# A change to a kernel

A Trainium2 kernel in Tile for eight cores. Each change is traced through the code before it is run; then its result is given, and at the end why.

## The inputs

From the reference program:

~~~python
kernel_name = 'mk_early_fusion_d1_tok_img1024_r4_171921'
~~~

The reference program's inputs, by name, type and shape, before any split over the cores:

~~~text
x: bfloat16 [16, 3, 112, 112]
txt: bfloat16 [16, 77, 256]
L0_tok_W: bfloat16 [256, 768]
L0_tok_b: bfloat16 [256]
L0_attn_W_attn: bfloat16 [3072, 256]
L0_attn_b_attn: bfloat16 [3072]
L0_attn_W_proj: bfloat16 [256, 1024]
L0_attn_b_proj: bfloat16 [256]
L0_ffn_in_proj_w: bfloat16 [4, 768, 256]
L0_ffn_in_proj_b: bfloat16 [4, 768]
L0_ffn_out_proj_w: bfloat16 [4, 256, 256]
L0_ffn_out_proj_b: bfloat16 [4, 256]
L0_ffn_ln1_w: bfloat16 [4, 256]
L0_ffn_ln1_b: bfloat16 [4, 256]
L0_ffn_lin1_w: bfloat16 [4, 1024, 256]
L0_ffn_lin1_b: bfloat16 [4, 1024]
L0_ffn_lin2_w: bfloat16 [4, 256, 1024]
L0_ffn_lin2_b: bfloat16 [4, 256]
L0_ffn_ln2_w: bfloat16 [4, 256]
L0_ffn_ln2_b: bfloat16 [4, 256]
L0_ffn_gate_w: bfloat16 [4, 256]
L0_ffn_gate_b: bfloat16 [4]
~~~

## The kernel

This version passes the check below. Parts that the changes do not touch are left out, as marked.

~~~python
from concourse import mybir
import concourse.bass as bass
from concourse.replica_groups import PhysicalAddress, get_dma_mask_from_physical, logical_to_physical_core_id
BF = mybir.dt.bfloat16
F32 = mybir.dt.float32
U32 = mybir.dt.uint32
ACT = mybir.ActivationFunctionType
OP = mybir.AluOpType
ET = mybir.EngineType
T = 126
EPS = 1e-5
GROUP = [list(range(8))]
PAIRS = ("core_a", "core_b")
ALL8 = PAIRS + ("hbm",)
def input_shard_spec():
    return {
        "x": (ALL8, None, None, None),
        "txt": (ALL8, None, None),
        "L0_attn_W_proj": (None, ALL8),
        "L0_ffn_in_proj_w": (PAIRS, "hbm", None),
        "L0_ffn_out_proj_w": (PAIRS, None, "hbm"),
        "L0_ffn_lin1_w": (PAIRS, "hbm", None),
        "L0_ffn_lin2_w": (PAIRS, None, "hbm"),
    }
PHASE = 8.52
PRIO = {
    "late": 4.44, "warm": 3040, "idle": 5547, "image": 1.52, "text": 1.74, "wtA": 3.37, "wtC": 1.17, "wtB": 4.89,
    "wa0": -4.37, "wa1": 11.62, "wa2": -4.92, "wa3": -2.17, "tables": -6.38, "sa": 4.65, "si": 11.59, "sl1": 6.65,
    "sl2": 3.6, "mask0": 2.71, "mask1": 0.77, "qk0": 2.57, "qk1": 7.49, "qk2": 7.98, "qk3": 0.51, "qk4": 5.75,
    "qk5": 8.25, "qk6": 7.45, "qk7": 3.11, "v00": 9.52, "v01": 9.81, "v10": 11.0, "v11": 16.28, "guard": 16.2,
    "s00": 4.85, "s01": 3.65, "s10": 8.03, "s11": 11.62, "e0a": 7.78, "e0b": 7.15, "e0c": 7.05, "e0d": 11.61,
    "e1a": 10.81, "e1b": 10.9, "e1c": 2.42, "e1d": 11.19, "e2a": 11.49, "e2b": 10.61, "e2c": 10.78, "e2d": 12.64,
    "e3a": 11.05, "e3b": 11.19, "e3c": 11.19, "e3d": 15.14, "attn0": 8.08, "proj0": 12.57, "x2T0": 6.04, "gate0": 7.86,
    "gw0": 7.34, "h20": -4.52, "acc0": 3.02, "attn1": 13.6, "proj1": 4.39, "x2T1": 1.71, "gate1": 1.82, "gw1": 6.64,
    "h21": 6.38, "acc1": 7.36, "hi": 6.32,
}
def idle(t, cols=0, fixed=True):
    c = Cost(t)
    c.cols = cols
    c.fixed = fixed
    return c
class Event:
    def __init__(self, t=None):
        self.t = t
def O(**c):
    return ("op", list(c.items()), False)
def N(**c):
    return ("op", list(c.items()), True)
class Cost(float):
    cols = None
    fixed = False
def pe(cols, n=1, dyn=0):
    c = Cost(max(cols / 1950.0, n * 0.03, dyn * 0.107))
    c.cols = cols
    return c
class Proc:
    def __init__(self, gen, prio, t):
        self.gen, self.prio, self.ready, self.pend, self.eng, self.req = gen, prio, t, t, None, None
class Sched:
    def __init__(self, banks, filler):
        self.t = {e: 0.0 for e in "PAVG"}
        self.t["P"] = 0.8
        self.filler = filler
        self.recent = []
        self.ticks = {}
        self.lead = 0
        self.warm = False
        self.free = [(0.0, i) for i in range(banks)]
        self.granted, self.held = [], {}
        self.procs = []
    def add(self, gen, prio=0, t=0.0):
        p = Proc(gen, prio, t)
        self.procs.append(p)
        self.step(p, None)
    def step(self, p, val):
        while True:
            try:
                r = p.gen.send(val)
            except StopIteration:
                self.procs.remove(p)
                return
            val = None
            if r[0] == "free":
                self.free += [(max(p.ready, p.pend), x if isinstance(x, int) else self.held.pop(id(x))) for x in r[1:]]
                self.free.sort()
            elif r[0] == "prio":
                p.prio = r[1]
            elif r[0] == "delay":
                p.ready += r[1]
            elif r[0] == "join":
                p.ready = max(p.ready, p.pend)
            elif r[0] == "set":
                r[1].t = max(p.ready, p.pend)
            elif r[0] == "add":
                self.add(r[1], p.prio if len(r) < 3 else r[2], max(p.ready, p.pend))
            else:
                p.req = r
                return
    def start(self, p):
        r = p.req
        if r[0] == "wait":
            return None if r[1].t is None else (max(p.ready, r[1].t), 0, None)
        if r[0] == "bank":
            return None if len(self.free) < r[1] else (max(p.ready, self.free[r[1] - 1][0]), 0, None)
        best = None
        for e, c in r[1]:
            lat = 0.0 if p.eng is None else 0.25 if p.eng == "P" and e != "P" else 0.02 if p.eng == e == "P" else 0.14
            s = max(self.t[e], p.ready + lat)
            if best is None or s + c < best[0] + best[1]:
                best = (s, c, e)
        return best
    def tick(self, t):
        return int((t + PHASE) / 3.413)
    def hot(self, t):
        return self.ticks.get(self.tick(t) - 1, 0) >= 3060
    def count(self, t, cols):
        k = self.tick(t)
        self.ticks[k] = self.ticks.get(k, 0) + cols
    def fill(self):
        t = self.t["P"]
        self.filler()
        self.recent.append((t, 512))
        self.count(t, 512)
        self.t["P"] = t + (0.27 if self.hot(t) else 0.43)
    def run(self):
        for _ in range(self.lead):
            self.fill()
        while self.procs:
            cand = [(self.start(p), p) for p in self.procs]
            cand = [(s, p) for s, p in cand if s is not None]
            assert cand, "nothing can run"
            lo = min(s[0] for s, _ in cand)
            s, p = min((x for x in cand if x[0][0] <= lo + 0.06), key=lambda x: (x[1].prio, x[0][0]))
            if s[1]:
                s, p = min((x for x in cand if x[0][1] and x[0][2] == s[2] and x[0][0] < s[0] + 0.5 * s[1]
                            and (x[1] is p or x[1].prio < p.prio - 0.3)), key=lambda x: (x[1].prio, x[0][0]))
            r = p.req
            if r[0] == "wait":
                p.ready = s[0]
                self.step(p, None)
            elif r[0] == "bank":
                p.ready = max(p.ready, self.free[r[1] - 1][0])
                self.granted = [x[1] for x in self.free[:r[1]]]
                del self.free[:r[1]]
                self.step(p, None)
            else:
                if s[2] == "P":
                    while s[0] - self.t["P"] > 0.3:
                        self.recent = [x for x in self.recent if x[0] > self.t["P"] - 3.4]
                        if sum(x[1] for x in self.recent) < PRIO["idle"]:
                            self.fill()
                        else:
                            self.t["P"] += 0.1
                    self.recent = [x for x in self.recent if x[0] > self.t["P"] - 3.4]
                    if self.warm and sum(x[1] for x in self.recent) < PRIO["warm"]:
                        self.fill()
                        s = (max(s[0], self.t["P"]), s[1], s[2])
                    c = getattr(s[1], "cols", None)
                    cols = s[1] * 1200 if c is None else c
                    self.recent.append((s[0], cols))
                    self.count(s[0], cols)
                    if not self.hot(s[0]) and isinstance(s[1], Cost) and not s[1].fixed:
                        s = (s[0], s[1] * 1.62, s[2])
                end = s[0] + s[1]
                self.t[s[2]] = end
                p.eng = s[2]
                if r[2]:
                    p.pend = max(p.pend, end)
                else:
                    p.ready = end
                self.step(p, s[2])
class K:
    def __init__(self, tc, ins, outs):
        self.tc, self.nc, self.ins, self.out = tc, tc.nc, ins, outs[0]
    def loads(self):
        nc, sb, ins = self.nc, self.sb, self.ins
        sp, ac = nc.sync.dma_start, nc.scalar.dma_start
        self.xA = xA = sb.tile([42, 16, 112], BF, name="xA")
        sp(out=xA[:], in_=ins["x"].rearrange("b c (g p) w -> (b c g) p w", p=16))
        self.wtok = wtok = sb.tile([128, 2, 768], BF, name="wtok")
        ac(out=wtok[:], in_=ins["L0_tok_W"].rearrange("(c p) k -> p c k", p=128))
        self.raw = raw = sb.tile([128, 16, 256], BF, name="raw")
        wv = ins["L0_attn_W_attn"].rearrange("(s m p) d -> p s m d", s=3, p=128)
        rv = raw[:].rearrange("p (s m) d -> p s m d", s=2)
        rows = self.rows1
        sp(out=self.tokb[0:1], in_=ins["L0_tok_b"].rearrange("(a d) -> a d", a=1))
        self.txt = txt = sb.tile([77, 2, 256], BF, name="txt")
        sp(out=txt[:], in_=ins["txt"].rearrange("b t d -> t b d"))
        sp(out=rv[:, 0, 0:2, :], in_=wv[:, 0, 0:2, :])
        ac(out=rv[:, 1, 0:2, :], in_=wv[:, 1, 0:2, :])
        sp(out=self.bt[0:16], in_=ins["L0_attn_b_attn"].rearrange("(m p) -> m p", p=128)[0:16])
        sp(out=rv[:, 0, 2:8, :], in_=wv[:, 0, 2:8, :])
        ac(out=rv[:, 1, 2:8, :], in_=wv[:, 1, 2:8, :])
        sa = sb.tile([128, 4, 128], BF, name="sh_a")
        sp(out=sa[:, 2:4, :], in_=ins["L0_attn_W_proj"].rearrange("(o p) d -> p o d", p=128))
        pid = nc.sync.partition_id()
        sp(out=sa[:, 0:2, :].rearrange("p k d -> p (k d)"), in_=ins["L0_attn_W_attn"][bass.ds(pid * 128 + 2048, 128), :])
        sp(out=rows[0:1, 512:1536], in_=ins["L0_attn_b_attn"].rearrange("(a d) -> a d", a=1)[:, 2048:3072])
        si = sb.tile([128, 8, 128], BF, name="sh_i")
        sp(out=si[:, 0:6, :].rearrange("p (o k) d -> p o (k d)", k=2),
           in_=ins["L0_ffn_in_proj_w"].rearrange("e (o p) d -> p (e o) d", p=128))
        sp(out=si[:, 6:8, :], in_=ins["L0_ffn_out_proj_w"].rearrange("e (o p) d -> p (e o) d", p=128))
        s1 = sb.tile([128, 8, 128], BF, name="sh_1")
        sp(out=s1[:].rearrange("p (o k) d -> p o (k d)", k=2),
           in_=ins["L0_ffn_lin1_w"].rearrange("e (o p) d -> p (e o) d", p=128))
        s2 = sb.tile([128, 8, 128], BF, name="sh_2")
        sp(out=s2[:].rearrange("p (o k) d -> p o (k d)", k=4),
           in_=ins["L0_ffn_lin2_w"].rearrange("e (o p) d -> p (e o) d", p=128))
        self.sh = [sa, si, s1, s2]
        sp(out=rows[0:1, 256:512], in_=ins["L0_attn_b_proj"].rearrange("(a d) -> a d", a=1))
        self.gw = gw = sb.tile([4, 256], BF, name="gw")
        sp(out=gw[:], in_=ins["L0_ffn_gate_w"][:, :])
        self.gb = gb = sb.tile([1, 4], BF, name="gb")
        sp(out=gb[:], in_=ins["L0_ffn_gate_b"].rearrange("(a e) -> a e", a=1))
    def late(self):
        nc, ins = self.nc, self.ins
        sp = nc.sync.dma_start
# ... lines 218 to 230 left out
    def consts(self):
        nc, sb = self.nc, self.sb
        g, v = nc.gpsimd, nc.vector
        def tile(shape, dt, name):
            t = sb.tile(shape, dt, name=name)
            setattr(self, name, t)
            return t
        def sel(t, pattern, op, fill, base, cm):
            g.affine_select(out=t, in_=t, pattern=pattern, compare_op=op, fill=fill, base=base, channel_multiplier=cm)
# ... lines 240 to 290 left out
        tmp = sb.tile([128, 4, 2], F32, name="partmp")
# ... lines 292 to 300 left out
        self.res = [sb.tile([128, 256], BF, name=f"res{b}") for b in range(2)]
# ... lines 302 to 313 left out
        tile([128, 4, 1024], BF, "wa")
        tile([128, 8, 512], BF, "wa2")
        tile([128, 8], F32, "gT")
        tile([1, 4], F32, "gbf")
    def mm(self, shape=(128, 512), dt=F32):
        bank = self.S.granted.pop(0)
        t = self.ps.tile(list(shape), dt, name="mm", tag=f"mm{bank}")
        self.S.held[id(t)] = bank
        self.keepalive.append(t)
        return t
    def cp(self, e, out, in_):
        if e == "A":
            self.nc.scalar.copy(out=out, in_=in_)
        elif e == "V":
            self.nc.vector.tensor_copy(out=out, in_=in_)
        else:
            self.nc.gpsimd.tensor_copy(out=out, in_=in_)
    def mul(self, *a, **k):
        self.nc.tensor.matmul(*a, **k)
    def tr(self, out, in_):
        n = in_.partition_size()
        self.nc.tensor.transpose(out, in_, self.idb[0:n, 0:n])
    def sel(self, r, n):
        return self.idb[:, r:r + n].unsqueeze(2).to_broadcast([128, n, T])
    def wblock(self, blocks, out, ev):
        n = len(blocks)
        yield ("bank", 1)
        pt = self.mm((128, 1024), BF)
        for i in range(0, n, 4):
            yield O(P=pe(128, 1) * min(4, n - i))
            for j in range(i, min(n, i + 4)):
                self.tr(pt[:, j * 128:j * 128 + 128], blocks[j])
        e = yield O(V=0.6 * n / 8, A=0.9 * n / 8)
        self.cp(e, out, pt[:, 0:n * 128])
        yield ("free", pt)
        yield ("set", ev)
    def share(self, idx, order, name):
# ... lines 351 to 353 left out
        every = self.wa2 if name == "a" else self.sb.tile([128, 8, n], BF, name=f"w_{name}")
# ... lines 355 to 366 left out
    def image(self):
        nc, sb = self.nc, self.sb
        yield ("wait", self.dma["x"])
        xB = sb.tile([42, 2, 7, 128], BF, name="xB")
        for h, e, lo, hi in ((0, "A", 0, 5), (1, "V", 0, 7), (0, "V", 5, 7)):
            yield N(**{e: (0.12 if e == "A" else 0.077) * (hi - lo) + 0.03})
            self.cp(e, xB[:, h, lo:hi].rearrange("j w (p i) -> j w p i", i=16),
                    self.xA[:, h * 8:h * 8 + 8, lo * 16:hi * 16].rearrange("j p (w i) -> j w p i", i=16))
        yield ("join",)
        yield ("add", self.late(), PRIO["late"])
        yield ("bank", 2)
        px = [self.mm((128, 7, 42), BF) for _ in range(2)]
# ... lines 379 to 397 left out
        xn = sb.tile([98, 256], BF, name="xni")
        yield from self.norm(ph[:], xn[:])
        self.hi = sb.tile([98, 256], BF, name="hi")
        def keep():
            yield O(A=0.28)
            nc.scalar.copy(out=self.hi[:], in_=ph[:])
            yield ("free", ph)
        yield ("add", keep(), PRIO["hi"])
        yield ("bank", 1)
        pt = self.mm((128, 2, 98), BF)
# ... lines 408 to 414 left out
    def text(self):
        nc, sb, w = self.nc, self.sb, self.work
        yield ("wait", self.dma["txt"])
        mv = w.tile([77, 2, 2], F32, name="mvt", bufs=1)
        for b in range(2):
            st = w.tile([T, 6], F32, name="st")
# ... lines 421 to 424 left out
        rs = w.tile([77, 2], F32, name="rst", bufs=1)
# ... lines 426 to 429 left out
        xn = sb.tile([77, 2, 256], BF, name="xnt")
# ... lines 431 to 444 left out
    def stats(self, src, cost=0.34):
        nc, w = self.nc, self.work
        n = src.partition_size()
        st = w.tile([T, 6], F32, name="st")
        yield O(V=cost)
        nc.vector.bn_stats(out=st[0:n], in_=src)
        mv = w.tile([T, 2], F32, name="mv")
        yield O(V=0.08)
        nc.vector.bn_aggr(out=mv[0:n], in_=st[0:n])
        rs = w.tile([T, 1], F32, name="rs")
# ... lines 455 to 459 left out
    def norm(self, src, dst):
        mv, rs = yield from self.stats(src)
        yield O(V=0.45)
        self.nc.vector.tensor_scalar(out=dst, in0=src, scalar1=mv[:, 0:1], scalar2=rs, op0=OP.subtract, op1=OP.mult)
    def tables(self):
        nc = self.nc
        yield ("wait", self.dma["g"])
# ... lines 467 to 496 left out
    def values(self, b, half):
# ... lines 498 to 504 left out
        for k in range(2):
            self.mul(pv[:], lhsT=self.hT[:, k, b, :], rhs=self.wa2[:, half * 4:half * 4 + 4, k * 128:k * 128 + 128],
                     start=False, stop=(k == 1))
        e = yield O(V=0.6, A=0.48)
# ... lines 509 to 511 left out
    def mask(self, b):
        nc, sb, w = self.nc, self.sb, self.work
        yield ("wait", self.ev["qk0"])
        yield ("bank", 1)
        pb = self.mm((T, 2, T))
        yield O(P=0.2)
        self.mul(pb[:, 0, :], lhsT=self.qk_[0:64, 0, 0, b, :], rhs=self.qk_[0:64, 0, 1, b, :], start=True, stop=True)
        s0 = w.tile([T, T], F32, name="s0", bufs=2)
# ... lines 520 to 524 left out
        wk = w.tile([T, T], F32, name="wk", bufs=2)
        yield O(V=0.2)
        nc.vector.scalar_tensor_tensor(out=wk[:], in0=ff, scalar=-1.0, in1=self.neg[:], op0=OP.mult, op1=OP.add)
        ec = w.tile([T, T], F32, name="ec", bufs=2)
        yield N(A=0.3)
        nc.scalar.activation(out=ec[:], in_=ff, func=ACT.Exp, scale=-1.0)
        nff = sb.tile([T, T], F32, name=f"nff{b}")
# ... lines 532 to 535 left out
        m8 = w.tile([T, 8], F32, name="m8", bufs=2)
# ... lines 537 to 541 left out
        keep = sb.tile([T, T], F32, name=f"keep{b}")
        yield O(V=0.2)
        nc.vector.scalar_tensor_tensor(out=keep[:], in0=wk[:], scalar=-2e38, in1=self.dg[:], op0=OP.is_lt, op1=OP.max)
        m = w.tile([T, T], BF, name="m", bufs=2)
# ... lines 546 to 552 left out
        mT = self.mT[b] = sb.tile([T, T], BF, name=f"mT{b}")
# ... lines 554 to 557 left out
    def scores(self, b, g):
# ... lines 559 to 570 left out
        s = [self.mm((T, 4, T)) for _ in range(2)]
        yield O(P=idle(0.55, 504, False))
        for c in range(4):
            for r in range(2):
# ... lines 575 to 590 left out
    def safe_p(self, out, qk, scale, bias):
# ... lines 592 to 599 left out
        t = w.tile([T, 4, T], F32, name="sf_t", bufs=1)
        mx = w.tile([T, 4], F32, name="sf_m", bufs=1)
# ... lines 602 to 610 left out
        p = w.tile([T, 4, T], BF, name="sf_p", bufs=1)
# ... lines 612 to 619 left out
    def attn(self, b):
        nc, w = self.nc, self.work
        pT = self.pT[b]
        yn = w.tile([T, 16, 64], BF, name="yn", tag="f")
# ... lines 624 to 626 left out
        def scale(h0, n, py):
            rz = self.rz[:, b * 16 + h0:b * 16 + h0 + n]
            yield O(V=0.09)
            nc.vector.reciprocal(out=rz, in_=py[:, :, 64])
            yield O(V=0.34)
            nc.vector.tensor_tensor(out=yn[:, h0:h0 + n, :], in0=py[:, :, 0:64],
                                    in1=rz.unsqueeze(2).to_broadcast([T, n, 64]), op=OP.mult)
            yield ("free", py)
            yield ("set", done[h0 // 4])
# ... lines 636 to 649 left out
        yT = w.tile([128, 8, T], BF, name="yT", tag="f")
# ... lines 651 to 655 left out
        self.mul(po[:], lhsT=self.shift[:], rhs=self.txt[:, b, :], start=False, stop=False)
        self.mul(po[:], lhsT=self.shI[:, b, :], rhs=self.hi[:], start=False, stop=False)
        yield O(P=pe(1024))
        for c in range(8):
# ... lines 660 to 665 left out
        for c in range(8):
            if c % 4 == 0:
                yield O(P=pe(4 * 256))
            self.mul(po[:], lhsT=yT[:, c, :], rhs=self.wa2[:, c, 256:512], start=False, stop=(c == 7))
        yield ("set", self.ev[f"po{b}"])
        h2 = self.h2[:, b, :]
        kept = Event()
        def keep():
            yield O(A=0.28)
            nc.scalar.copy(out=h2, in_=po[:])
            yield ("set", kept)
            yield ("set", self.ev[f"h2{b}"])
        yield ("add", keep(), PRIO[f"h2{b}"])
        st = w.tile([T, 6], F32, name="st")
        yield O(V=0.34)
        nc.vector.bn_stats(out=st[:], in_=po[:])
        mv = w.tile([T, 2], F32, name="mv")
        yield O(V=0.08)
        nc.vector.bn_aggr(out=mv[:], in_=st[:])
        nm = w.tile([T, 1], F32, name="nm", bufs=2)
        yield N(V=0.08)
        nc.vector.tensor_scalar(out=nm[:], in0=mv[:, 0:1], scalar1=-1.0, scalar2=None, op0=OP.mult)
        rs = w.tile([T, 1], F32, name="rs")
# ... lines 689 to 694 left out
        xb = w.tile([T, 256], BF, name="xb", bufs=2)
# ... lines 696 to 708 left out
    def gate(self, b, nm, rs, kept):
# ... lines 710 to 712 left out
        ps = self.mm((128, 16))
        yield O(P=idle(0.6))
        for k in range(2):
            self.mul(ps[:, k:k + 1], lhsT=self.h2[:, b, k * 128:k * 128 + 128], rhs=rs[:], start=True, stop=False)
            self.mul(ps[:, k:k + 1], lhsT=nm[:].to_broadcast([T, 128]), rhs=rs[:], start=False, stop=True)
        xm = w.tile([128, 2], F32, name="xm", bufs=2)
        yield O(V=0.08)
        nc.vector.tensor_scalar(out=xm[:], in0=ps[:, 0:2], scalar1=1.0 / T, scalar2=None, op0=OP.mult)
        yield O(P=idle(0.4))
        for k in range(2):
            self.mul(ps[0:1, 4:8], lhsT=xm[:, k:k + 1], rhs=self.gT[:, k * 4:k * 4 + 4], start=(k == 0), stop=(k == 1))
        lg = w.tile([1, 8], F32, name="lg", bufs=2)
        nc.gpsimd.memset(lg[:, 4:8], -1e30)
        yield O(V=0.08)
        nc.vector.tensor_tensor(out=lg[:, 0:4], in0=ps[0:1, 4:8], in1=self.gbf[:], op=OP.add)
        mx = w.tile([1, 8], F32, name="mx", bufs=2)
        ix = self.ix[b]
        yield O(V=0.16)
        nc.vector.max_with_indices(out_max=mx[:], out_indices=ix[:], in_=lg[:])
        yield ("add", self.gatew(b, mx, ps), PRIO[f"gw{b}"])
        self.S.warm = not self.safe
        yield O(P=idle(1.9))
        self.exp_of[b] = [nc.values_load(ix[0:1, s:s + 1], engines=[ET.PE], min_val=0, max_val=3,
                                         skip_runtime_bounds_check_because="index of the largest of four") for s in range(2)]
        yield ("set", self.ev[f"e{b}"])
        offs = [nc.values_load(ix[0:1, s:s + 1], engines=[ET.SP], min_val=0, max_val=3,
                               skip_runtime_bounds_check_because="index of the largest of four") * 2048 for s in range(2)]
        for s in range(2):
            for i, src in enumerate((self.wl1, self.wl2)):
                nc.sync.dma_start(out=self.own[b * 2 + s][:, i * 2048:i * 2048 + 2048], in_=src[:, bass.ds(offs[s], 2048)])
            yield ("set", self.ev[f"w{b * 2 + s}"])
    def gatew(self, b, mx, ps):
        nc, sb, w = self.nc, self.sb, self.work
        ng = w.tile([1, 1], F32, name="ng", bufs=2)
        yield O(V=0.08)
        nc.vector.tensor_scalar(out=ng[:], in0=mx[:, 0:1], scalar1=-1.0, scalar2=None, op0=OP.mult)
        ge = w.tile([1, 4], F32, name="ge", bufs=2)
        gs = w.tile([1, 1], F32, name="gs", bufs=2)
        yield O(A=0.3)
        nc.scalar.activation(out=ge[:], in_=mx[:, 0:4], func=ACT.Exp, bias=ng[:], accum_out=gs[:])
        yield O(V=0.08)
        nc.vector.reciprocal(out=gs[:], in_=gs[:])
        yield O(V=0.14)
        nc.vector.tensor_scalar(out=ge[:, 0:2], in0=ge[:, 0:2], scalar1=gs[:], scalar2=None, op0=OP.mult)
        yield O(P=idle(0.45))
        self.mul(ps[:, 8:10], lhsT=self.onesf[:], rhs=ge[:, 0:2], start=True, stop=True)
        gv = self.gv[b]
        yield O(V=0.08)
        nc.vector.tensor_copy(out=gv[:], in_=ps[:, 8:10])
        yield ("free", ps)
        gl = w.tile([128, 2, T], BF, name="gl", bufs=2)
        for s in range(2):
            yield O(V=0.2)
            nc.vector.tensor_scalar(out=gl[:, s, :], in0=self.esel[:, 3, :], scalar1=gv[:, s:s + 1], scalar2=None, op0=OP.mult)
        yield ("wait", self.ev[f"e{b}"])
        yield ("prio", PRIO[f"acc{b}"])
        yield ("bank", 1)
        pa = self.mm((T, 256))
        yield O(P=0.45)
        for s in range(2):
            self.mul(pa[:], lhsT=gl[:, s, :], rhs=self.erows[:, bass.ds(self.exp_of[b][s] * 256, 256)], start=(s == 0), stop=(s == 1))
        yield ("wait", self.ev[f"h2{b}"])
        yield O(V=0.38)
        nc.vector.tensor_tensor(out=self.acc[:, b, :], in0=pa[:], in1=self.h2[:, b, :], op=OP.add)
        yield ("free", pa)
        yield ("set", self.ev[f"acc{b}"])
    def expert(self, b, slot):
        nc, sb, w = self.nc, self.sb, self.work
        yield ("wait", self.ev[f"x2T{b}"])
        yield ("wait", self.ev[f"e{b}"])
        rank = b * 2 + slot
        e = self.exp_of[b][slot]
        base = e * 2048
        xT = self.x2T[:, b]
        tab = self.etab[:].rearrange("p e f -> p (e f)")[:, bass.ds(e * 128, 128)]
        row = self.erows[:, bass.ds(e * 256, 256)]
        yield ("bank", 2)
        pq = self.mm((128, 512))
        pk = self.mm((128, 512))
        pqv = pq[:, 0:2 * T].rearrange("p (c t) -> p c t", c=2)
        pkv = pk[:, 0:2 * T].rearrange("p (c t) -> p c t", c=2)
        def proj(dst, m):
            for k in range(2):
                o = m // 3 * 1024 + k * 384 + m % 3 * 128
                self.mul(dst, lhsT=self.wi[:, bass.ds(base + o, 128)], rhs=xT[:, k, :], start=(m >= 2 and k == 0), stop=(k == 1),
                         skip_group_check=True)
        yield O(P=pe(504, 4, 4))
        for m in (2, 3):
            proj(pkv[:, m - 2, :], m)
        yield O(P=pe(756, 5, 5))
        self.mul(pqv, lhsT=tab, rhs=self.sel(0, 2), start=True, stop=True)
        for m in (0, 1):
            proj(pqv[:, m, :], m)
        self.mul(pq[:, 256:268], lhsT=tab, rhs=self.idb[:, 8:20], start=True, stop=True)
        qm = w.tile([128, 2, 2, T], BF, name="qm")
        kT = w.tile([128, 2, T], BF, name="kf")
        nw = self.nw[b * 2 + slot] = w.tile([128, 12], F32, name="nw")
        yield ("add", self.keys(b, slot, kT, pk, pkv, row, base))
        eng = yield O(A=0.72, V=0.78)
        for p in range(2):
            if eng == "A":
                nc.scalar.activation(out=qm[:, p], in_=pqv, func=ACT.Identity, scale=self.par[:, p:p + 1])
            else:
                nc.vector.tensor_scalar(out=qm[:, p], in0=pqv, scalar1=self.par[:, p:p + 1], scalar2=None, op0=OP.mult)
        yield ("wait", self.ev[f"k{b * 2 + slot}"])
        def cols():
            yield O(**{eng: 0.1})
            self.cp(eng, nw[:], pq[:, 256:268])
            yield ("free", pq)
        yield ("add", cols())
        yield ("prio", PRIO[f"e{rank}b"])
        pT = w.tile([T, 4, 4, T], BF, name="pT")
        for half in range(2):
            if self.safe:
                for r in (half * 2, half * 2 + 1):
                    rr = slice(r * 32, r * 32 + 32)
                    yield from self.safe_p(pT[:, r], [(qm[rr, i % 2, i // 2, :], kT[rr, i // 2, :]) for i in range(4)], 0.25, None)
                yield ("set", self.ev[f"f{b * 2 + slot}{half}"])
                continue
            yield ("bank", 2)
            s = [self.mm((T, 4, T)) for _ in range(2)]
            yield O(P=idle(0.36, 252, False))
            for c in range(2):
                for r in range(2):
                    rr = slice((half * 2 + r) * 32, (half * 2 + r) * 32 + 32)
                    self.mul(s[r][:, c * 2:c * 2 + 2, :], lhsT=kT[rr, c, :], rhs=qm[rr, :, c, :], start=True, stop=True)
            yield ("add", self.exps(pT, half, s, b * 2 + slot))
        for half in range(2):
            yield ("wait", self.ev[f"f{b * 2 + slot}{half}"])
        yield ("wait", self.ev[f"fv{b * 2 + slot}"])
        yield ("prio", PRIO[f"e{rank}c"])
        v = self.vF[:, b * 2 + slot]
        yield ("bank", 1)
        po = self.mm((T, 16, 17))
        yield O(P=idle(1.0, 272, False))
        for r in range(4):
            for c in range(2):
                for p in range(2):
                    h = c * 8 + r * 2 + p
                    self.mul(po[:, h, :], lhsT=pT[:, r, c * 2 + p, :], rhs=v[:, h, :], start=True, stop=True)
        i0 = 32 + (b * 2 + slot) * 16
        rz = self.rz[:, i0:i0 + 16]
        yield O(V=0.1)
        nc.vector.reciprocal(out=rz, in_=po[:, :, 16])
        yield ("set", self.ev[f"z{b * 2 + slot}"])
        on = w.tile([T, 16, 16], BF, name="on")
        yield O(V=0.36)
        nc.vector.tensor_tensor(out=on[:], in0=po[:, :, 0:16], in1=rz.unsqueeze(2).to_broadcast([T, 16, 16]), op=OP.mult)
        yield ("free", po)
        yield ("bank", 1)
        pt = self.mm((128, 2, T), BF)
        onf = on[:].rearrange("q h d -> q (h d)")
        yield O(P=0.25)
        for k in range(2):
            self.tr(pt[:, k, :], onf[:, k * 128:k * 128 + 128])
        oT = w.tile([128, 2, T], BF, name="oT")
        eng = yield O(A=0.27, V=0.25)
        self.cp(eng, oT[:], pt[:])
        yield ("free", pt)
        yield ("bank", 1)
        pr = self.mm((T, 256))
        yield O(P=pe(1024, 5, 3))
        self.mul(pr[:], lhsT=self.esel[:, 0, :], rhs=row, start=True, stop=False)
        for k in range(2):
            self.mul(pr[:, k * 128:k * 128 + 128], lhsT=xT[:, k, :], rhs=self.idb[:], start=False, stop=False)
        for k in range(2):
            self.mul(pr[:], lhsT=oT[:, k, :], rhs=self.wi[:, bass.ds(base + k * 1024 + 768, 256)], start=False, stop=(k == 1))
        yield ("set", self.ev[f"o{b * 2 + slot}"])
        n1 = w.tile([T, 256], BF, name="n1")
        yield from self.norm(pr[:], n1[:])
        yield ("free", pr)
        yield ("bank", 1)
        pt = self.mm((128, 512), BF)
        p1 = pt[:, 0:2 * T].rearrange("p (k t) -> p k t", k=2)
        yield O(P=0.25)
        for k in range(2):
            self.tr(p1[:, k, :], n1[:, k * 128:k * 128 + 128])
        x1 = w.tile([128, 2, T], BF, name="x1")
        nw = self.nw[b * 2 + slot]
        eng = yield O(V=0.52, A=0.69)
        for k in range(2):
            if eng == "A":
                nc.scalar.activation(out=x1[:, k, :], in_=p1[:, k, :], func=ACT.Identity, scale=nw[:, 8 + k:9 + k],
                                     bias=nw[:, 10 + k:11 + k])
            else:
                nc.vector.tensor_scalar(out=x1[:, k, :], in0=p1[:, k, :], scalar1=nw[:, 8 + k:9 + k], scalar2=nw[:, 10 + k:11 + k],
                                        op0=OP.mult, op1=OP.add)
        yield ("free", pt)
        yield ("prio", PRIO[f"e{rank}d"])
        lw = w.tile([T, 256], F32, name="lw", bufs=3)
        yield ("add", self.lnw(lw, row, b, slot))
        f = w.tile([128, 8, T], BF, name="f")
        own = self.own[b * 2 + slot]
        yield ("wait", self.ev[f"w{b * 2 + slot}"])
        for half in range(2):
            yield ("bank", 1)
            pf = self.mm((128, 4, T))
            for j in range(4):
                yield O(P=pe(2 * T, 2))
                for k in range(2):
                    o = half * 1024 + k * 512 + j * 128
                    self.mul(pf[:, j, :], lhsT=own[:, o:o + 128], rhs=x1[:, k, :], start=(k == 0), stop=(k == 1))
            yield ("add", self.relu(f, half, pf, b * 2 + slot))
        yield ("bank", 1)
        p2 = self.mm((T, 256))
        yield O(P=pe(512, 3, 1))
        self.mul(p2[:], lhsT=self.esel[:, 1, :], rhs=row, start=True, stop=False)
        for k in range(2):
            self.mul(p2[:, k * 128:k * 128 + 128], lhsT=x1[:, k, :], rhs=self.idb[:], start=False, stop=False)
        for half in range(2):
            yield ("wait", self.ev[f"r{b * 2 + slot}{half}"])
            yield O(P=pe(1024, 4))
            for c in range(half * 4, half * 4 + 4):
                self.mul(p2[:], lhsT=f[:, c, :], rhs=own[:, 2048 + c * 256:2304 + c * 256], start=False, stop=(c == 7))
        st = w.tile([T, 6], F32, name="st")
        yield O(V=0.34)
        nc.vector.bn_stats(out=st[:], in_=p2[:])
        mv = w.tile([T, 2], F32, name="mv")
        yield O(V=0.08)
        nc.vector.bn_aggr(out=mv[:], in_=st[:])
        rs = w.tile([T, 1], F32, name="rs")
        rt, tt = Event(), Event()
        def root():
            yield O(A=0.19)
            nc.scalar.activation(out=rs[:], in_=mv[:, 1:2], func=ACT.Ln, bias=self.eps[0:T, :])
            yield O(A=0.1)
            nc.scalar.activation(out=rs[:], in_=rs[:], func=ACT.Exp, scale=-0.5)
            yield ("set", rt)
        t = w.tile([T, 256], F32, name="t", bufs=3)
        def scale():
            yield ("wait", tt)
            yield ("wait", rt)
            yield ("wait", self.ev[f"a{b}" if slot else f"acc{b}"])
            dst = self.res[b][0:T, :] if slot else self.acc[:, b, :]
            yield O(V=0.4)
            nc.vector.scalar_tensor_tensor(out=dst, in0=t[:], scalar=rs[:], in1=self.acc[:, b, :], op0=OP.mult, op1=OP.add)
            yield ("set", self.ev[f"out{b}" if slot else f"a{b}"])
        yield ("add", root())
        yield ("add", scale())
        yield O(V=0.42)
        nc.vector.scalar_tensor_tensor(out=t[:], in0=p2[:], scalar=mv[:, 0:1], in1=lw[:], op0=OP.subtract, op1=OP.mult)
        yield ("free", p2)
        yield ("set", tt)
    def lnw(self, lw, row, b, slot):
        yield ("bank", 1)
        pl = self.mm((T, 256))
        yield O(P=pe(256, 1, 1))
        self.mul(pl[:], lhsT=self.esel[:, 4, :], rhs=row, start=True, stop=True)
        gate = self.gv[b][0:T, slot:slot + 1]
        eng = yield O(A=0.4, V=0.35)
        if eng == "A":
            self.nc.scalar.activation(out=lw[:], in_=pl[:], func=ACT.Identity, scale=gate)
        else:
            self.nc.vector.tensor_scalar(out=lw[:], in0=pl[:], scalar1=gate, scalar2=None, op0=OP.mult)
        yield ("free", pl)
    def exps(self, pT, half, s, i):
        for r in range(2):
            yield O(A=0.48)
            self.nc.scalar.activation(out=pT[:, half * 2 + r], in_=s[r][:], func=ACT.Exp, scale=0.25)
            yield ("free", s[r])
        yield ("set", self.ev[f"f{i}{half}"])
    def relu(self, f, half, pf, i):
        nc = self.nc
        nw = self.nw[i]
        eng = yield O(A=1.0, V=1.03)
        for j in range(4):
            c = half * 4 + j
            if eng == "A":
                nc.scalar.activation(out=f[:, c, :], in_=pf[:, j, :], func=ACT.Relu, bias=nw[:, c:c + 1])
            else:
                nc.vector.tensor_scalar(out=f[:, c, :], in0=pf[:, j, :], scalar1=nw[:, c:c + 1], scalar2=0.0, op0=OP.add, op1=OP.max)
        yield ("free", pf)
        yield ("set", self.ev[f"r{i}{half}"])
    def keys(self, b, slot, kT, pk, pkv, row, base):
        xT = self.x2T[:, b]
        i = b * 2 + slot
        pv = pk[0:T, 256:512]
        eng = yield O(A=0.27, V=0.33)
        self.cp(eng, kT[:], pkv)
        yield ("set", self.ev[f"k{i}"])
        yield O(P=pe(768, 3, 3))
        self.mul(pv, lhsT=self.esel[:, 2, :], rhs=row, start=True, stop=False)
        for k in range(2):
            self.mul(pv, lhsT=xT[:, k, :], rhs=self.wi[:, bass.ds(base + 1024 + k * 384 + 128, 256)], start=False, stop=(k == 1))
        v = self.vF[:, i]
        eng = yield O(V=0.35, A=0.28)
        self.cp(eng, v[:, :, 0:16], pv.rearrange("k (h d) -> k h d", d=16))
        yield ("free", pk)
        yield ("set", self.ev[f"fv{i}"])
    def body(self):
        sb = self.sb
        self.dma = {k: Event(t) for k, t in dict(x=2.63, wt=4.2, txt=4.1, w0=5.1, w1=7.3, sa=7.9, si=9.0, sl1=10.0, sl2=10.8, g=13.0).items()}
        names = ["hT", "tT", "wtA", "wtB", "wtC", "wv"] + [f"wa{i}" for i in range(4)] + [f"qk{i}" for i in range(8)]
        names += [f"{a}{b}" for a in ("v0", "v1", "m", "p0", "p1", "x2T", "e", "acc", "a", "po", "y", "h2", "out") for b in range(2)]
        names += [f"{a}{i}" for a in ("fv", "w", "z", "o", "k") for i in range(4)]
        names += [f"{a}{i}{h}" for a in "fr" for i in range(4) for h in range(2)]
        self.ev = {n: Event() for n in names}
        self.nff, self.mT, self.exp_of, self.nw = {}, {}, {}, {}
        self.ix = [self.sb.tile([1, 8], U32, name=f"ix{b}") for b in range(2)]
        self.gv = [self.sb.tile([128, 2], F32, name=f"gv{b}") for b in range(2)]
        self.safe = False
        self.pT = [self.work.tile([T, 2, 2, 4, T], BF, name="pT") for _ in range(2)]
        dummy = self.pw.tile([128, 512], F32, name="warm")
        def filler():
            self.mul(dummy[:], lhsT=self.wz[:, 0:128], rhs=self.wz[:], start=True, stop=True)
        flat = [self.raw[:].rearrange("p m d -> p (m d)"), self.wa[:].rearrange("p g d -> p (g d)"),
                self.sb.tile([128, 4096], BF, name="own2")[:], self.sb.tile([128, 4096], BF, name="own3")[:]]
        self.own = [flat[0], flat[1], flat[2], flat[3]]
        self.keepalive = []
        S = self.S = Sched(7, filler)
        S.lead = 7
        def after(d, gen):
            yield ("wait", self.dma[d])
            yield from gen
        S.add(self.image(), PRIO["image"])
        S.add(self.text(), PRIO["text"])
        wt = [self.wtok[:, i % 2, i // 2 * 128:i // 2 * 128 + 128] for i in range(12)]
        wT = self.wT[:].rearrange("p a b -> p (a b)")
        for i, n in enumerate(("wtA", "wtB", "wtC")):
            S.add(after("wt", self.wblock(wt[i * 4:i * 4 + 4], wT[:, i * 512:i * 512 + 512], self.ev[n])), PRIO[n])
        for g in range(4):
            blk = [self.raw[:, i * 8 + c, k * 128:k * 128 + 128] for c in (2 * g, 2 * g + 1) for i in range(2) for k in range(2)]
            S.add(after("w0" if g == 0 else "w1", self.wblock(blk, self.wa[:, g, :], self.ev[f"wa{g}"])), PRIO[f"wa{g}"])
        S.add(self.tables(), PRIO["tables"])
        for i, (order, name) in enumerate(([[0, 1, 2, 3], "a"], ([0, 2, 4, 1, 3, 5, 6, 7], "i"),
                                           ([0, 2, 4, 6, 1, 3, 5, 7], "l1"), ([0, 4, 1, 5, 2, 6, 3, 7], "l2"))):
            S.add(self.share(i, order, name), PRIO["s" + name])
        S.add(self.qk(0), PRIO["qk0"])
        for b in range(2):
            S.add(self.mask(b), PRIO[f"mask{b}"])
        for c in range(1, 8):
            S.add(self.qk(c), PRIO[f"qk{c}"])
        for b in range(2):
            for half in range(2):
                S.add(self.values(b, half), PRIO[f"v{b}{half}"])
        S.add(self.guard(), PRIO["guard"])
        self.layers(S)
        self.est = dict(S.t)
        print("EST", self.est, sorted((round(e.t, 1), n) for n, e in self.ev.items()))
    def layers(self, S):
        for b in range(2):
            for g in range(2):
                S.add(self.scores(b, g), PRIO[f"s{b}{g}"])
            S.add(self.attn(b), PRIO[f"attn{b}"])
        for i in range(4):
            if self.safe:
                S.run()
            S.add(self.expert(i // 2, i % 2), PRIO[f"e{i}a"])
        S.run()
    def guard(self):
        nc, sb = self.nc, self.sb
        ok = sb.tile([T, 104], F32, name="ok")
        def inside(src, c0, n, lo, hi):
            if lo is not None:
                yield O(V=0.13)
                nc.vector.tensor_scalar(out=ok[:, c0:c0 + n], in0=src, scalar1=lo, scalar2=None, op0=OP.is_ge)
                yield O(V=0.13)
                nc.vector.scalar_tensor_tensor(out=ok[:, c0:c0 + n], in0=src, scalar=hi, in1=ok[:, c0:c0 + n], op0=OP.is_le,
                                               op1=OP.mult)
            else:
                yield O(V=0.13)
                nc.vector.tensor_scalar(out=ok[:, c0:c0 + n], in0=src, scalar1=hi, scalar2=None, op0=OP.is_le)
        for i in range(4):
            yield ("wait", self.ev[f"z{i}"])
        yield from inside(self.rz[:, 0:32], 0, 32, 1e-16, 1e13)
        yield from inside(self.es[:], 96, 8, None, 1e13)
        yield from inside(self.rz[:, 32:96], 32, 64, 1e-30, 1e26)
        for i in range(4):
            yield ("wait", self.ev[f"o{i}"])
        yield ("bank", 1)
        pk = self.mm((128, 104))
        yield O(P=0.25)
        self.mul(pk[:], lhsT=self.onesT[:], rhs=ok[:], start=True, stop=True)
        mine = sb.tile([128, 1], F32, name="cnt")
        yield O(V=0.2)
        nc.vector.reduce_sum(out=mine[:], in_=pk[:], axis=mybir.AxisListType.X)
        yield ("free", pk)
        every = sb.tile([128, 8, 1], F32, name="cnts")
        with self.tc.collective(replica_groups=GROUP, shared_outs=[every[:]], sems=1, stream="guard") as cc:
            (recv,) = cc.sems
            cc.remote_dma_broadcast_einops(every[:], mine[:], remote_sem=recv, repeat="R p f -> S p R f")
            cc.wait_inc(recv, 16, acquire=[every[:]])
        self.cnts = every
    def fallback(self):
        nc = self.nc
        self.safe = True
        for e in self.ev.values():
            e.t = 0.0
        for n in [f"{a}{b}" for a in ("p0", "p1", "x2T", "e", "acc", "a", "po", "y", "h2", "out") for b in range(2)] + \
                [f"{a}{i}" for a in ("fv", "w", "z", "o", "k") for i in range(4)] + \
                [f"{a}{i}{h}" for a in "fr" for i in range(4) for h in range(2)]:
            self.ev[n].t = None
        for b in range(2):
            nff, keep = self.nff[b]
            nc.vector.tensor_tensor(out=keep[:], in0=keep[:], in1=self.cz[:], op=OP.mult)
            nc.vector.tensor_tensor(out=nff[:], in0=nff[:], in1=keep[:], op=OP.mult)
            nc.vector.tensor_scalar(out=keep[:], in0=keep[:], scalar1=-1.0, scalar2=1e30, op0=OP.add, op1=OP.mult)
            nc.vector.tensor_tensor(out=nff[:], in0=nff[:], in1=keep[:], op=OP.add)
        self.pT = [self.work.tile([T, 2, 2, 4, T], BF, name="pT") for _ in range(2)]
        self.S = Sched(7, lambda: None)
        self.layers(self.S)
    def run(self):
        nc, tc = self.nc, self.tc
        with tc.sbuf_pool(name="sb", bufs=1) as sb, tc.sbuf_pool(name="work", bufs=4) as work, \
                tc.psum_pool(name="ps", bufs=1) as ps, tc.psum_pool(name="pw", bufs=1) as pw:
            self.sb, self.work, self.ps, self.pw = sb, work, ps, pw
            with tc.manual_schedule(engines={ET.PE, ET.DVE, ET.Activation}):
                self.consts()
                self.loads()
                self.body()
                cnt = self.sb.tile([1, 1], F32, name="least")
                nc.vector.tensor_reduce(out=cnt[:], in_=self.cnts[0:1].rearrange("p r f -> p (r f)"), axis=mybir.AxisListType.X,
                                        op=OP.min)
                self.cnti = self.sb.tile([1, 1], U32, name="cnti")
# ... lines 1127 to 1145 left out
        slots, stores, held = [[], []], [[], []], [[], []]
# ... lines 1147 to 1170 left out
def kernel(tc, ins, outs):
    K(tc, ins, outs).run()
~~~

## The check

Each version is built for the chip and then run in the instruction-level simulator with its race detector on. The run must end, and the outputs must be finite and agree with the reference within bounds. A version can fail by a data race, a semaphore race, a deadlock, NaN or inf, wrong values, a read of memory that it has not written, or a refusal by the build. The simulator fills memory that was never written with NaN and refuses most reads of bytes that still belong to an earlier tile. Tile gives a tile its slot at its first write; tiles of one tag take their slots in the order in which the code first writes them, while other ready work may be reordered; a deadlock over slots is found when the kernel is built.

## Change 1, to the kernel above

~~~diff
--- before.py
+++ after.py
@@ -24,15 +24,15 @@
     }
 PHASE = 8.52
 PRIO = {
-    "late": 4.44, "warm": 3040, "idle": 5547, "image": 1.52, "text": 1.74, "wtA": 3.37, "wtC": 1.17, "wtB": 4.89,
-    "wa0": -4.37, "wa1": 11.62, "wa2": -4.92, "wa3": -2.17, "tables": -6.38, "sa": 4.65, "si": 11.59, "sl1": 6.65,
-    "sl2": 3.6, "mask0": 2.71, "mask1": 0.77, "qk0": 2.57, "qk1": 7.49, "qk2": 7.98, "qk3": 0.51, "qk4": 5.75,
-    "qk5": 8.25, "qk6": 7.45, "qk7": 3.11, "v00": 9.52, "v01": 9.81, "v10": 11.0, "v11": 16.28, "guard": 16.2,
-    "s00": 4.85, "s01": 3.65, "s10": 8.03, "s11": 11.62, "e0a": 7.78, "e0b": 7.15, "e0c": 7.05, "e0d": 11.61,
-    "e1a": 10.81, "e1b": 10.9, "e1c": 2.42, "e1d": 11.19, "e2a": 11.49, "e2b": 10.61, "e2c": 10.78, "e2d": 12.64,
-    "e3a": 11.05, "e3b": 11.19, "e3c": 11.19, "e3d": 15.14, "attn0": 8.08, "proj0": 12.57, "x2T0": 6.04, "gate0": 7.86,
-    "gw0": 7.34, "h20": -4.52, "acc0": 3.02, "attn1": 13.6, "proj1": 4.39, "x2T1": 1.71, "gate1": 1.82, "gw1": 6.64,
-    "h21": 6.38, "acc1": 7.36, "hi": 6.32,
+    "late": 6.76, "warm": 2855, "idle": 4133, "image": 1.65, "text": 3.53, "wtA": 9.07, "wtC": 8.67, "wtB": 1.87,
+    "wa0": 3.6, "wa1": 7.51, "wa2": -2.87, "wa3": 0.56, "tables": -4.14, "sa": 10.79, "si": -0.03, "sl1": 7.16,
+    "sl2": 2.91, "mask0": -3.1, "mask1": -4.9, "qk0": -11.56, "qk1": 6.28, "qk2": 7.11, "qk3": -5.34, "qk4": 8.54,
+    "qk5": 9.43, "qk6": 4.19, "qk7": -3.82, "v00": 10.35, "v01": 8.79, "v10": 12.08, "v11": 11.53, "guard": 16.92,
+    "s00": 3.51, "s01": 3.11, "s10": 8.49, "s11": 11.36, "e0a": 7.06, "e0b": 2.39, "e0c": 9.5, "e0d": 12.03,
+    "e1a": 10.08, "e1b": 19.84, "e1c": 2.64, "e1d": 9.35, "e2a": 17.73, "e2b": 9.94, "e2c": -0.79, "e2d": 4.18,
+    "e3a": 7.46, "e3b": 7.82, "e3c": 11.89, "e3d": 12.11, "attn0": 5.59, "proj0": 11.44, "x2T0": 11.06, "gate0": 13.31,
+    "gw0": 5.68, "h20": 2.34, "acc0": 6.32, "attn1": 14.75, "proj1": -2.7, "x2T1": 4.76, "gate1": -9.06, "gw1": 1.69,
+    "h21": -0.39, "acc1": 3.14, "hi": 5.57,
 }
 def idle(t, cols=0, fixed=True):
     c = Cost(t)
~~~

### Trace

**Step 1. The diff, hunk by hunk.** There is one hunk, in `PRIO`.
- "warm" goes from 3040 to 2855 and "idle" from 5547 to 4133. Both are read only in `Sched.run` as thresholds for `self.fill()`.
- All other keys are priorities passed to `S.add`, `("add", ...)` or `("prio", ...)`.
- No shape, tag, `bufs`, index, semaphore or matmul flag changes. The order in which generators emit instructions changes, and so does the number of filler matmuls.

**Step 2. What a priority can do.** `Sched.run` builds `cand`, takes `lo`, and picks by `x[1].prio` among those starting within 0.06, with one further look at the chosen engine. `start` returns `None` for an event whose `t is None`. A priority thus never lets a generator cross a `("wait", ...)`. `manual_schedule` covers PE, DVE and Activation, so emission order is taken to be their program order. Danger lies where a reader is emitted before its writer with no event between, where more tiles of a tag are live than it has slots, or where no process can run.

**Step 3. Fillers.** `filler` writes `dummy`, from its own pool `pw`, and reads `wz`. The fill loop either calls `fill()`, advancing `self.t["P"]`, or adds 0.1, so it ends for any threshold. The results of `dummy` are used in no printed line. Closed.

**Step 4. Could PSUM banks be handed out twice, or run out?** `mm` pops a granted bank and uses `tag=f"mm{bank}"`. `("free", ...)` follows the last emitted read, for example after `self.cp(eng, kT[:], pkv)` and the read of `pv` in `keys`. In `keys`, `pv` uses `start=True` in bank `pk`, which clears the bits of the zero region as the Trainium skill's PSUM page describes. Those matmuls are emitted after the `pkv` sums are complete and copied, and the bank tile orders the rest.

For exhaustion, 7 banks exist. An expert holding `pq` and `pk` waits on `k{i}`, and `keys` sets that event without asking for a bank. `p2` waits on `r{i}{half}`, and `relu` asks for no bank. `gatew` frees `ps` before it asks for `pa`. "e1b" at 19.84 makes expert 1 wait behind others at `("bank", 2)` while it holds no bank that the others need, since `cols` and `keys` return `pq` and `pk` independently. The attn bank lines are partly left out; the printed waits show no cycle.

**Step 5. Tag "pT", 4 slots.** On the normal path there are six tiles: `self.pT[0]`, `self.pT[1]` and four expert tiles. Expert tiles of batch b are written after `x2T{b}` and `e{b}`, thus after attn b has consumed its tile. With attn0 done and attn1 not, at most `pT[1]`, e0 and e1 live: three. With both done, four expert tiles. The bound of four holds in either batch order.

**Step 6. Tag "f", 4 slots.** `yn` and `yT` per batch plus four `f` tiles. Before either attn ends: `yn0, yT0, yn1, yT1`, four. After attn0: f0, f1, `yn1`, `yT1`, four. After both: f0 to f3, four. Closed by `("wait", self.ev[f"x2T{b}"])`.

**Step 7. Tags "rs" and "mv", 4 slots.** An attn `rs` lives until the gate matmul. "gate0" at 13.31 lengthens that life, but e0 and e1 cannot begin before `e0`, which is set after those matmuls. Live at worst: attn1 plus one each for e0 and e1, or one for each of four experts, because the norm's `rs` is finished before `root` writes the later one. An expert's `mv` is likewise one at a time, and `st` dies at `bn_aggr`.

**Step 8. Are three slots enough for "lw" and "t"?** Four experts write each. The fourth `lw` stalls only if the other three are all unread when it is emitted. `lw` of expert 0 is read by the `t` instruction after `p2`. New values: e0d 12.03, e1d 9.35, e2d 4.18, e3d 12.11. Expert 1 is pushed late by 19.84, while experts 2 and 3 need attn1 at 14.75 and gate1 first. Expert 0 therefore has a long head start and should have read its `lw` and `t` before the fourth is written. `t` of slot 0 also waits for `acc0` at 6.32, a short chain. This is an estimate from priorities, not a line that forbids it, so a deadlock here remains possible but unlikely.

**Step 9. Readers without an event.** `self.hi` is written by `keep()` at "hi" 5.57 and read in attn with no printed wait. `keep` becomes ready right after the image norm, needs only ACT, and attn reads after scores and mask, far later in model time. The chooser goes by start time first, so an idle ACT takes it. ACT would need to be fully claimed by lower numbers throughout, which the waits of qk, mask and scores on PE make implausible.

`self.wa2` is read by values and attn; share writes it when name is "a". "sa" at 10.79 makes it later, and the wait lines in values are left out. The event "wv" exists in `names`. `self.wi` and `self.wl1` belong to shares waiting for model times 9.0 and 10.0, well before any gate or expert.

**Step 10. Reused weight memory.** `own[0]` is `raw` and `own[1]` is `wa`. gate0 writes them by DMA after attn0, whose heads need all eight qk groups, so the `wblock` and qk reads are emitted earlier. Tile then orders the DMA behind those accesses.

**Step 11. Collectives and late loads.** The order of the shares may change, but all eight cores run one program, so it changes alike. `late` is added at an early model time, and `tables` waits for 13.0. Both bodies are partly left out.

**Step 12. Fallback.** `safe_p` uses `bufs=1` tags, so interleaved score generators could matter. Their relative order is s01, s00, s10, s11 both before and after. `attn0` moves from just above s10 to below it. The body is partly left out, so it supports no fault. Experts run one at a time under `if self.safe: S.run()`.

**Step 13. Weighing.** No fault follows from the printed lines. Data order rests on events and Tile dependencies, and most tag bounds hold for any priorities. The riskiest access is the fourth `lw` or `t` with three slots, answered by the gap between batch 0 and batch 1 that `x2T1` and `e1` impose. A pass is forecast, with a slot deadlock as the leading alternative.

Verdict before the run: it passes the check (chance of passing: 88 in 100).

### Result

The version deadlocked.

~~~text
concourse.bass_interp.DeadlockException: Deadlock detected!
Tile lw_1313 (needed by I-1346, InstTensorScalarPtr from kernel.py::966) is waiting for a slot of tag 'lw' (without tag= or offset=, a tile's tag is its name) of pool 'work' (bufs=3); all of that tag's slots are held by lw_1103, lw_1232, lw_1275.
Tile mm_1393 (needed by I-1398, InstMatmult from kernel.py::332) is waiting for a slot of tag 'mm2' of pool 'ps' (bufs=1); all of that tag's slots are held by mm_1328.
If the tiles on a line above must be live at the same time, raise bufs= for their tag or give some of them another tag.
Core 0, ins I-1349, InstTensorScalarPtr from kernel.py::953 deadlocked waiting for instruction I-1346, InstTensorScalarPtr from kernel.py::966 to start in instruction I-1349
Core 0, ins I-1361, InstBNStats from kernel.py::929 deadlocked waiting for instruction I-1349, InstTensorScalarPtr from kernel.py::953 to start in instruction I-1361
Core 0, ins I-1367, InstBNStatsAggregate from kernel.py::932 deadlocked waiting for instruction I-1361, InstBNStats from kernel.py::929 to complete in instruction I-1367
Core 0, ins I-1376, InstTensorScalarPtr from kernel.py::953 deadlocked waiting for instruction I-1367, InstBNStatsAggregate from kernel.py::932 to complete in instruction I-1376
Core 0, ins I-1376, InstTensorScalarPtr from kernel.py::953 deadlocked waiting for instruction I-1349, InstTensorScalarPtr from kernel.py::953 to start in instruction I-1376
Core 0, ins I-1376, InstTensorScalarPtr from kernel.py::953 deadlocked waiting for instruction I-1361, InstBNStats from kernel.py::929 to start in instruction I-1376
Core 0, ins I-1379, InstActivation from kernel.py::937 deadlocked waiting for instruction I-1367, InstBNStatsAggregate from kernel.py::932 to complete in instruction I-1379
Core 0, ins I-1384, InstActivation from kernel.py::939 deadlocked waiting for instruction I-1379, InstActivation from kernel.py::937 to complete in instruction I-1384
[cut]
~~~

## Trying a fix

Step 8's fourth `lw` is the fault: `lw_1313`, for I-1346 at line 966, finds three slots held, while I-1349 at line 953, a reader, queues behind it. Four slots are needed; writing the product into `lw` also removes `t`'s three-slot limit without adding memory. The message is cut.

~~~diff
--- before.py
+++ after.py
@@ -900,5 +900,5 @@
         yield ("free", pt)
         yield ("prio", PRIO[f"e{rank}d"])
-        lw = w.tile([T, 256], F32, name="lw", bufs=3)
+        lw = w.tile([T, 256], F32, name="lw", bufs=4)
         yield ("add", self.lnw(lw, row, b, slot))
         f = w.tile([128, 8, T], BF, name="f")
@@ -939,5 +939,4 @@
             nc.scalar.activation(out=rs[:], in_=rs[:], func=ACT.Exp, scale=-0.5)
             yield ("set", rt)
-        t = w.tile([T, 256], F32, name="t", bufs=3)
         def scale():
             yield ("wait", tt)
@@ -946,10 +945,10 @@
             dst = self.res[b][0:T, :] if slot else self.acc[:, b, :]
             yield O(V=0.4)
-            nc.vector.scalar_tensor_tensor(out=dst, in0=t[:], scalar=rs[:], in1=self.acc[:, b, :], op0=OP.mult, op1=OP.add)
+            nc.vector.scalar_tensor_tensor(out=dst, in0=lw[:], scalar=rs[:], in1=self.acc[:, b, :], op0=OP.mult, op1=OP.add)
             yield ("set", self.ev[f"out{b}" if slot else f"a{b}"])
         yield ("add", root())
         yield ("add", scale())
         yield O(V=0.42)
-        nc.vector.scalar_tensor_tensor(out=t[:], in0=p2[:], scalar=mv[:, 0:1], in1=lw[:], op0=OP.subtract, op1=OP.mult)
+        nc.vector.scalar_tensor_tensor(out=lw[:], in0=p2[:], scalar=mv[:, 0:1], in1=lw[:], op0=OP.subtract, op1=OP.mult)
         yield ("free", p2)
         yield ("set", tt)
~~~

The normal path makes four `lw` tiles, one per expert, so four slots can hold them even when all await their final scale. The fallback runs its experts one at a time. Six 1 KiB slots become four, so space shrinks. The in-place instruction uses equal shapes and types, as `guard` already does with `ok`. A different tag, possibly in left-out lines, could still hide a deadlock, but the printed four-slot bounds hold. Chance of passing: 88 in 100.

The patched version passed the check.

The run confirms that the patched version passes the check; it was not run on a chip. The patch cures the fault: four slots serve the four experts in any order, and all new priorities stay. It gives up early release, since each `lw` slot is now held until the final scale. Raising the slots and merging `t` into `lw` were tested together, so the need for the merge is not proven.

## Why change 1 failed

A queue kept in emission order blocks itself when a tile's first write waits for a slot whose release stands behind that write on the same queue. Here I-1346, the Vector write of the fourth `lw`, waits for a slot, and I-1349, an expert's read of `lw` on the same engine, waits for I-1346 to start. This rests on the slot rule given under the check and on the message. `Sched` models engines and banks, never pool slots. Before the change there were also three slots; likely that emission order placed one read ahead of the fourth write, and no event forced it.

On a chip. The build stops while the instructions are being ordered, so no program exists and nothing reaches a chip.

The trace in hindsight. Step 8 found the place and the condition, but answered it with "Expert 0 therefore has a long head start". No line gives that. `self.lnw` waits for nothing but a bank, and its process is added before its expert reaches `("wait", self.ev[f"w{b * 2 + slot}"])`, so `lw` can be written well before the feed-forward matmuls that its reader needs.

Step 8 also listed "e2d" at 4.18 without noting that the lower number is preferred, so expert 2's last part, `lnw` included, ranks ahead of expert 0's at 12.03. The new values may also narrow the supposed gap: "x2T0" is 11.06 and "gate0" 13.31, against "x2T1" 4.76 and "gate1" -9.06. Step 8 cited attn1 and gate1 as delays without setting these four side by side.

Step 13 then called the risk "answered by" the gap from `x2T1` and `e1`. Those events make batch 1 wait for its own attention and gate; neither waits for an expert of batch 0 to read its `lw`. Steps 5 to 7 bound their tags at four; step 8 needed three and had no such bound.

Step 8 also named `t`; the patched version drops that tile and keeps its value in `lw`.

To carry over. When a change reorders emission under a manual schedule, count the tiles of each tag against its slots. Accept fewer slots than tiles only if something in the code, such as an event, a bank grant, a `S.run()` in between or the order within one process, puts the last use of the earlier tile ahead of the write that needs its slot. A priority or an estimated head start does not force that order.
